# A change to a kernel

A Trainium2 kernel in raw Bass. Each change is traced through the code before it is run; then its result is given, and at the end why.

## The inputs

From the reference program:

~~~python
kernel_name = 'mk_gnn_ffn_d1_gnn_r8_6b59af'
~~~

The reference program's inputs, by name, type and shape:

~~~text
x: float32 [1250, 512]
src: int32 [20000]
dst: int32 [20000]
L0_gnn_Wq: float32 [512, 2048]
L0_gnn_bq: float32 [2048]
L0_gnn_Wk: float32 [512, 2048]
L0_gnn_bk: float32 [2048]
L0_gnn_Wv: float32 [512, 2048]
L0_gnn_bv: float32 [2048]
L0_gnn_Wskip: float32 [512, 2048]
L0_gnn_bskip: float32 [2048]
L0_gnn_Wlin: float32 [2048, 512]
L0_gnn_blin: float32 [512]
L0_gnn_gamma: float32 [512]
L0_gnn_beta: float32 [512]
L0_ffn_and_w1: float32 [160, 160]
L0_ffn_and_b1: float32 [160]
L0_ffn_and_w2: float32 [160, 160]
L0_ffn_and_b2: float32 [160]
L0_ffn_or_w1: float32 [160, 160]
L0_ffn_or_b1: float32 [160]
L0_ffn_or_w2: float32 [160, 160]
L0_ffn_or_b2: float32 [160]
L0_ffn_xor_w1: float32 [160, 160]
L0_ffn_xor_b1: float32 [160]
L0_ffn_xor_w2: float32 [160, 160]
L0_ffn_xor_b2: float32 [160]
~~~

## The kernel

This version passes the check below. Parts that the changes do not touch are left out, as marked.

~~~python
from contextlib import ExitStack
import numpy as np
import concourse.bass as bass
from concourse import mybir
F32 = mybir.dt.float32
F32R = mybir.dt.float32r
BF16 = mybir.dt.bfloat16
F16 = mybir.dt.float16
I32 = mybir.dt.int32
U16 = mybir.dt.uint16
U8 = mybir.dt.uint8
ALU = mybir.AluOpType
ACT = mybir.ActivationFunctionType
AX_X = mybir.AxisListType.X
N = 1250
E = 20000
D = 512
H = 4
P = 128
R = 128
NT = -(-N // R)
# ... lines 22 to 28 left out
NS = -(-N // P)
XW = NS * P
Q = 4
QR = P // Q
HALVES = [(0, NS // 2), (NS // 2, NS)]
LAST_ROWS = N - (NS - 1) * P
# ... lines 35 to 41 left out
BANK = 512
HID = 160
FEAT = 6
OPS = 3
ROW_FEAT = 2 * FEAT
FEAT_ROWS = 3 * OPS * ROW_FEAT
# ... lines 48 to 89 left out
def graph_layer(nc, x, src, dst, weights, bias_cols, blin, gamma, beta, mlp_w1, mlp_w2, mlp_b2, out):
    mats = nc.dram_tensor("products", [2 * H, P, 2, KC, D], F32).ap()
    regrouped = nc.dram_tensor("regrouped", [2, P, Q, NS * QR], F32).ap()
    with ExitStack() as ctx:
# ... lines 94 to 99 left out
        def sem(name):
            return ctx.enter_context(nc.semaphore(name))
# ... lines 102 to 108 left out
        ident = put("ident", [P, P], F32)
# ... lines 110 to 133 left out
        row_mask = put("row_mask", [FEAT_ROWS, 2], F32)
# ... lines 135 to 182 left out
        feat3 = put("feat3", [P, 3, OPS, ROW_FEAT], F32R)
        featT = put("featT", [FEAT_ROWS, R], F32R)
# ... lines 185 to 193 left out
        pT = put("pT", [P, 2, NS, P], F32R)
        y = put("y", [P, 2, NS, D], F32R)
        maskb = put("maskb", [P, N], BF16)
        prob = [put(f"prob{i}", [P, XW], F32) for i in range(2)]
        whole = put("whole", [P, Q, NS, QR], F32)
# ... lines 199 to 203 left out
        w1_parts = put("w1_parts", [FEAT_ROWS, 2, OPS * HID], F32R)
# ... lines 205 to 209 left out
        w1_raw = put("w1_raw", [FEAT_ROWS, 2, OPS * HID], F32)
# ... lines 211 to 213 left out
        ps_s = ctx.enter_context(nc.psum_tensor("ps_s", [P, 3 * BANK], F32))
        ps_t = ctx.enter_context(nc.psum_tensor("ps_t", [P, 2, BANK], F32))
        ps_o = ctx.enter_context(nc.psum_tensor("ps_o", [P, BANK], F32))
        ps_r = ctx.enter_context(nc.psum_tensor("ps_r", [P, 2, BANK], F32))
        wbank = [ps_t[:, 0, :], ps_t[:, 1, :], ps_o[:, :], ps_r[:, 0, :]]
        ps_brow = ps_r[0:4, 1, :]
        ps_uv = ps_s[0:2 * H, BANK:3 * BANK].rearrange("p (a n) -> p a n", a=2)
        ps_uvT = [ps_s[:, BANK * (1 + a):BANK * (1 + a) + KC * 2 * H] for a in range(2)]
        ps_bcast = [ps_s[0:R, 2 * BANK:3 * BANK], ps_r[0:R, 1, :]]
        ps_cd = ps_s[0:R, 0:NT * 2 * H].rearrange("p (t s h) -> p t h s", s=2, h=H)
        ps_cc = ps_s[0:R, NT * 2 * H:NT * 2 * H + H]
        ps_total = ps_s[0:1, BANK:BANK + NT * SUMS]
# ... lines 226 to 238 left out
        prod_out = [sem(f"prod_out{i}") for i in range(KC)]
        dve_step, pool_step, tail_step = sem("dve_step"), sem("pool_step"), sem("tail_step")
        ids_ready, consts_ready = sem("ids_ready"), sem("consts_ready")
        hi_ready = [sem(f"hi_ready{i}") for i in range(2)]
        split_ready = [sem(f"split_ready{i}") for i in range(2)]
        prod_done, prod_hi, prod_free = sem("prod_done"), sem("prod_hi"), sem("prod_free")
        ksplit_ready = sem("ksplit_ready")
        onehot_ready, onehot_used = sem("onehot_ready"), sem("onehot_used")
        packed_ready, count_saved = sem("packed_ready"), sem("count_saved")
        nibbles_ready = sem("nibbles_ready")
        total_done, total_ready, count_final = sem("total_done"), sem("total_ready"), sem("count_final")
        again_ready, again_used, again_saved = sem("again_ready"), sem("again_used"), sem("again_saved")
        ln_var, ln_rstd, xn_ready = sem("ln_var"), sem("ln_rstd"), sem("xn_ready")
        xt_done, xt_hi, xt_free = sem("xt_done"), sem("xt_hi"), sem("xt_free")
        bias_parts, uv_done, uv_saved, uvT_done = (sem("bias_parts"), sem("uv_done"), sem("uv_saved"),
                                                   sem("uvT_done"))
        pads_ready = sem("pads_ready")
        g0_ready, g0_taken = sem("g0_ready"), sem("g0_taken")
        cd_rows_done, cd_rows_saved, cd_done, cd_ready = (sem("cd_rows_done"), sem("cd_rows_saved"),
                                                          sem("cd_done"), sem("cd_ready"))
        brow_done, brow_saved, bcast_done, bcast_saved = (sem("brow_done"), sem("brow_saved"),
                                                          sem("bcast_done"), sem("bcast_saved"))
        skip_done, skip_free = sem("skip_done"), sem("skip_free")
        rot_done, rot_hi, rot_free = sem("rot_done"), sem("rot_hi"), sem("rot_free")
        scores_done, mask_ready, top_ready = sem("scores_done"), sem("mask_ready"), sem("top_ready")
# ... lines 264 to 270 stand in the diff
        xb_ready, res_ready = sem("xb_ready"), sem("res_ready")
        z_mean, z_square, z_rstd, z_scale = sem("z_mean"), sem("z_square"), sem("z_rstd"), sem("z_scale")
        rows_marked, w1_ready = sem("rows_marked"), sem("w1_ready")
        z_low_ready, choice_ready, gate_ready = sem("z_low_ready"), sem("choice_ready"), sem("gate_ready")
        feat_ready, featT_done, featT_ready = sem("feat_ready"), sem("featT_done"), sem("featT_ready")
        hid_done, hid_free = sem("hid_done"), sem("hid_free")
        o_scaled, o_ready = sem("o_scaled"), sem("o_ready")
# ... lines 278 to 283 stand in the diff
            return x_aside[0:R, t, :] if t < X_ASIDE else acc[0:R, t, :]
        def raw(n):
            return early[n - 2] if n in (2, 3) else stage[n % 2]
        def last_use(n):
            h, m = divmod(n, 5)
            return 3 * h + (0, 0, 1, 2, 2)[m]
        t_jobs = {2: [(1, 0), (1, 1)], 3: [(1, 2), (1, 3)], 5: [(2, 0)], 7: [(2, 1)]}
        next_jobs = {NT: [(0, 0), (0, 1)], NT + 1: [(0, 2), (0, 3)]}
        fill = {("y", t): t for t in range(NT - 2)}
        c = NT - 2
        for k in range(NT + 2):
            for job in t_jobs.get(k, []) + next_jobs.get(k, []):
                fill["t", job] = c
                c += 1
            if k < 2:
                fill["y", NT - 2 + k] = c
                c += 1
        LAST_Y = fill["y", NT - 1]
        LAST_T = fill["t", t_jobs[7][-1]]
        def side_fills(last, k):
            jobs = t_jobs.get(k, []) + ([] if last else next_jobs.get(k, []))
            return [(fill["t", job], *job) for job in jobs]
        def t_part(g, part):
            a, w = T_GROUPS[g]
            return ([part], w) if w == 4 else ([2 * part, 2 * part + 1], w)
# ... lines 309 to 313 left out
        at_prob = prob[0][0:R, 0:N]
# ... lines 315 to 323 left out
        def _(sp):
# ... lines 325 to 352 left out
            def regroup(h, d):
                n = NT * h + d
                sp.wait_ge(turned, n + 1)
                to = regrouped[d % 2].rearrange("(r a) q c -> q a r c", r=Q)
                for q in range(Q):
                    part = prob[1][QR * q:QR * q + QR, :].rearrange("p (r c) -> p r c", r=Q)
                    sp.dma_start(to[q], part).then_inc(stored, 16)
                sp.wait_ge(stored, 16 * Q * (n + 1))
                sp.wait_ge(pt_free, 2 * n + 1)
                sp.dma_start(whole[:].rearrange("p q k b -> p (q k b)"),
                             regrouped[d % 2].rearrange("p q c -> p (q c)")).then_inc(whole_in, 16)
            with sp.Fori(0, H - 1) as h:
                for d in range(NT):
                    regroup(h, d)
                    if d == 1:
                        sp.wait_ge(rot_done, rot(h, LAST_Y + 1))
                        sp.dma_start(mbuf[:].bitcast(F32), mats[bass.ds(2 * h + 3, 1)][0]).then_inc(m_in, 16)
                    if d == 7:
                        sp.wait_ge(rot_done, rot(h, LAST_T + 1))
                        sp.dma_start(gbuf[:].bitcast(F32), mats[bass.ds(2 * h + 2, 1)][0]).then_inc(g_in, 16)
            for d in range(2):
                regroup(H - 1, d)
            sp.wait_ge(rot_done, rot(H - 1, LAST_Y + 1))
            sp.dma_start(gamma_bc[0:R, :], gamma.partition_broadcast(R)).then_inc(tail_in, 16)
            sp.dma_start(beta_bc[0:R, :], beta.partition_broadcast(R)).then_inc(tail_in, 16)
            sp.dma_start(w2_bc[0:R, :], mlp_w2.partition_broadcast(R)).then_inc(tail_in, 16)
            sp.dma_start(b2_bc[0:R, :], mlp_b2.partition_broadcast(R)).then_inc(tail_in, 16)
            sp.dma_start(w1_raw[:], mlp_w1).then_inc(tail_in, 16)
            def load_x(t):
                rows = min(R, N - R * t)
                sp.dma_start(xres[t % 2][0:rows, :], x[R * t:R * t + rows, :]).then_inc(xres_in[t % 2], 16)
            def store(t):
                rows = min(R, N - R * t)
                sp.wait_ge(o_ready, t + 1)
                sp.dma_start(out[R * t:R * t + rows, :], acc[0:rows, t, :]).then_inc(out_done, 16)
            load_x(0)
# ... lines 389 to 395 stand in the diff
                sp.wait_ge(res_ready, d - 1)
                load_x(d)
            for t in range(NT - 4, NT):
                store(t)
            sp.wait_ge(out_done, 16 * NT)
        @block.gpsimd
        def _(pool):
            nc.gpsimd.iota(node_id[0:ER, :], [[1, XW]], base=0, channel_multiplier=0,
                           allow_small_or_imprecise_dtypes=True).then_inc(ids_ready, 1)
            nc.gpsimd.memset(ones[:], 1.0).then_inc(pool_step, 1)
            nc.gpsimd.memset(ident[:], 0.0).then_inc(pool_step, 1)
            nc.gpsimd.memset(sel[:], 0.0).then_inc(pool_step, 1)
            nc.gpsimd.memset(eps_pow[:], -0.5).then_inc(pool_step, 1)
            nc.gpsimd.memset(big[:], MASKED).then_inc(pool_step, 1)
            nc.gpsimd.memset(bpad[:].bitcast(F32), 0.0).then_inc(pool_step, 1)
            pool.wait_ge(pool_step, 6)
            nc.gpsimd.affine_select(out=ident[:], in_=ident[:], compare_op=ALU.not_equal, fill=1.0, base=0,
                                    pattern=[[-1, P]], channel_multiplier=1).then_inc(consts_ready, 1)
            nc.gpsimd.iota(bits_w[0:R, :], [[0, 4], [-1, 16]], base=16, channel_multiplier=0,
                           allow_small_or_imprecise_dtypes=True).then_inc(consts_ready, 1)
            nc.gpsimd.iota(nib_id[0:R, :], [[1, 16]], base=int(ROUND), channel_multiplier=0,
                           allow_small_or_imprecise_dtypes=True).then_inc(consts_ready, 1)
            nc.gpsimd.affine_select(out=sel[:, 0, :], in_=sel[:, 0, :], compare_op=ALU.is_ge, fill=1.0,
                                    base=-2, pattern=[[0, R]], channel_multiplier=1).then_inc(consts_ready, 1)
            nc.gpsimd.affine_select(out=sel[:, 1, :], in_=sel[:, 1, :], compare_op=ALU.is_ge, fill=1.0,
# ... lines 421 to 464 left out
            def choice(t):
# ... lines 466 to 471 left out
                nc.gpsimd.tensor_tensor(w[:, 2:3], s_act, w[:, 1:2], ALU.subtract).then_inc(choice_ready, 1)
            def gates(t):
# ... lines 474 to 476 left out
                link(nc.gpsimd.tensor_tensor(s_act, s_act, w[:, 2:3], ALU.subtract))
# ... lines 478 to 510 left out
        def _(act):
            def split_hi(p, odd):
                for n in operands(p):
                    if n % 2 == odd:
# ... lines 515 to 522 left out
                        nc.scalar.activation(opnd[n % 4][0][:], raw(n)[:], ACT.Copy).then_inc(hi_ready[odd], 1)
            def pack_counts(d):
# ... lines 525 to 528 left out
                nc.scalar.activation(packed[0:R, :], ps_s[0:R, 0:NP], ACT.Copy).then_inc(packed_ready, 1)
            def save_counts(d):
                act.wait_ge(nibbles_ready, d + 1)
                planes = count[0:R, d, :].rearrange("p (b two n) -> p two b n", two=2, n=NP)
                for half in range(2):
                    digits = nibble[half][0:R, :].bitcast(U8).rearrange("p (n b) -> p b n", b=4)
                    nc.scalar.activation(planes[:, half], digits[:, 0:PLANES // 2, :], ACT.Copy,
                                         accum_out=planesum[0:R, d, half:half + 1]).then_inc(count_saved, 1)
                top_byte = packed[0:R, :].bitcast(U8).rearrange("p (n b) -> p b n", b=4)[:, 3, :]
                nc.scalar.activation(spill[0:R, :], top_byte, ACT.Copy,
                                     accum_out=planesum[0:R, d, 2:3]).then_inc(count_saved, 1)
            def save_product_hi(p, i):
                h, kind = divmod(p, 3)
                if kind == K_PROD:
                    if h == 0:
                        act.wait_ge(prod_done, 4 * p + i + 1)
                        act.wait_ge(prod_free, 4 * p + i)
                        nc.scalar.activation(acc[:, i, :], wbank[bank_of("P", p, i)], ACT.Copy).then_inc(prod_free, 1)
                    if h == H - 1:
                        act.wait_ge(prod_free, 4 * p + i + 1)
                        act.wait_ge(prod_out[i], 32 * H)
                        nc.scalar.activation(prod[0][:, i, :], acc[:, i, :], ACT.Copy).then_inc(prod_hi, 1)
# ... lines 551 to 554 left out
                nc.scalar.activation(prod[0][:, i, :], wbank[bank_of("P", p, i)],
                                     ACT.Copy).then_inc(prod_hi, 1)
            def turned_hi(t):
                act.wait_ge(xt_done, t + 1)
                nc.scalar.activation(xT[0][:, :, R * t:R * t + R],
                                     wbank[bank_of("T", t)].rearrange("p (k r) -> p k r", k=KC),
                                     ACT.Copy).then_inc(xt_hi, 1)
# ... lines 562 to 566 left out
            for k in range(KC):
                for n in range(2):
                    act.wait_ge(first_in[n][k], 16)
                    nc.scalar.activation(opnd[n][0][:, k, :], stage[n][:, k, :], ACT.Copy).then_inc(first_hi, 1)
# ... lines 571 to 581 left out
                    split_hi(p + 1, 0)
                if i == 1 and 1 < p <= NT + 1:
                    save_counts(p - 2)
                if i == KC - 1 and 0 < p <= NT:
                    pack_counts(p - 1)
                for t, slot in NORMED:
                    if slot == (p, i):
                        norm_x(t)
            def mask(d):
                nc.scalar.activation(maskb[0:R, :], count[0:R, d, 0:N], ACT.Relu, scale=-MASKED,
                                     bias=big[0:R, 0:1]).then_inc(mask_ready, 1)
            def rotating_hi(h, local, kind, a):
                r = rot(h, local)
                act.wait_ge(rot_done, r + 1)
                if kind == "y":
                    nc.scalar.activation(y[:, 0, a, :], ps_r[:, local % 2, :], ACT.Copy).then_inc(rot_hi, 1)
                    return
                parts, w = t_part(*a)
                for j, c in enumerate(parts):
                    ins = nc.scalar.activation(t_slice(0, c, a[0]), t_bank(local, a[0], j), ACT.Identity,
                                               bias=g0_now[:, c:c + 1])
                ins.then_inc(rot_hi, 1)
            def whole_high(h, d, g):
                a, b = HALVES[g]
                act.wait_ge(whole_in, 16 * (NT * h + d + 1))
# ... lines 607 to 612 stand in the diff
                nc.scalar.activation(at_prob, at_prob, ACT.Exp, scale=SCALE,
                                     bias=nbias[0:R, d:d + 1]).then_inc(exp_done, 1)
            def next_mask(h, d):
                act.wait_ge(top_ready, NT * h + d + 2)
                mask((d + 1) % NT)
            def h_squares(t):
                act.wait_ge(acc_ready, NT * H + t + 1)
                nc.scalar.activation(mv[0:R, t, 0:1], stats[0:R, t, 0:1], ACT.Copy, scale=1.0 / D).then_inc(h_mean, 1)
                act.wait_ge(h_mean, t + 1)
                nc.scalar.activation(junk[0:R, :], acc[0:R, t, :], ACT.Square, scale=-1.0, bias=mv[0:R, t, 0:1],
                                     accum_out=stats[0:R, t, 1:2]).then_inc(h_square, 1)
            def z_squares(t):
                act.wait_ge(res_ready, t + 1)
                nc.scalar.activation(mv[0:R, t, 1:2], stats[0:R, t, 2:3], ACT.Copy, scale=1.0 / D).then_inc(z_mean, 1)
                act.wait_ge(z_mean, t + 1)
                nc.scalar.activation(junk[0:R, :], acc[0:R, t, :], ACT.Square, scale=-1.0, bias=mv[0:R, t, 1:2],
                                     accum_out=stats[0:R, t, 3:4]).then_inc(z_square, 1)
            def scale_rows(t):
                act.wait_ge(z_scale, t + 1)
                act.wait_ge(z_low_ready, t + 1)
                nc.scalar.activation(acc[0:R, t, :], acc[0:R, t, :], ACT.Identity, scale=stats[0:R, t, 4:5],
# ... lines 634 to 640 stand in the diff
            act.wait_ge(g0_ready, 1)
            take_g0(0)
            for c in range(KC):
                rotating_hi(0, c - KC, "t", (0, c))
            act.wait_ge(count_final, 1)
            mask(0)
            def head(h):
                for t in range(NT - 2):
                    rotating_hi(h, t, "y", t)
                for d in range(NT + 2):
                    if d < NT:
                        exponentials(h, d)
                        next_mask(h, d)
                    if d == NT:
                        take_g0(h + 1)
                    for local, g, half in side_fills(False, d):
                        rotating_hi(h, local, "t", (g, half))
                    if d < 2:
                        rotating_hi(h, fill["y", NT - 2 + d], "y", NT - 2 + d)
                    if 0 <= d - 1 < NT:
                        for g in range(2):
                            whole_high(h, d - 1, g)
            def last_head(h):
                for t in range(NT - 2):
                    rotating_hi(h, t, "y", t)
                for d in range(NT):
                    exponentials(h, d)
                    if d >= 3:
                        scale_rows(d - 3)
                    if d < NT - 1:
                        next_mask(h, d)
                    for local, g, half in side_fills(True, d):
                        rotating_hi(h, local, "t", (g, half))
                    if d < 2:
                        rotating_hi(h, fill["y", NT - 2 + d], "y", NT - 2 + d)
                    if d >= 1:
                        whole_high(h, d - 1, 0)
                    if d >= 3:
                        feat_copy(d - 3)
                    if d >= 1:
                        whole_high(h, d - 1, 1)
# ... lines 682 to 689 stand in the diff
                z_squares(NT - 2)
                scale_rows(NT - 2)
                feat_copy(NT - 2)
                h_squares(NT - 1)
                z_squares(NT - 1)
                scale_rows(NT - 1)
                feat_copy(NT - 1)
            with act.Fori(0, H - 1) as h:
                head(h)
            last_head(H - 1)
        @block.vector
        def _(dve):
            steps = [0]
            def link(ins):
                steps[0] += 1
                ins.then_inc(dve_step, 1)
                dve.wait_ge(dve_step, steps[0])
            def split_lo(p, odd):
                for n in operands(p):
                    if n % 2 == odd:
                        dve.wait_ge(hi_ready[odd], n // 2)
                        nc.vector.tensor_tensor(opnd[n % 4][1][:], raw(n)[:], opnd[n % 4][0][:].bitcast(F32),
                                                ALU.subtract).then_inc(split_ready[odd], 1)
            def onehots(some):
# ... lines 714 to 732 left out
            def skip_lo(i):
                dve.wait_ge(prod_hi, 8 * H + i + 1)
                nc.vector.tensor_tensor(prod[1][:, i, :], acc[:, i, :], prod[0][:, i, :].bitcast(F32),
                                        ALU.subtract).then_inc(ksplit_ready, 1)
            def save_product(p, some):
                h, kind = divmod(p, 3)
                for i in some:
# ... lines 740 to 744 left out
                        nc.vector.tensor_tensor(a, wbank[bank_of("P", p, i)], a, ALU.add).then_inc(prod_free, 1)
                        continue
                    dve.wait_ge(prod_hi, 4 * (2 * h + kind) + i + 1)
                    ins = nc.vector.tensor_tensor(prod[1][:, i, :], wbank[bank_of("P", p, i)], prod[0][:, i, :].bitcast(F32),
                                                  ALU.subtract)
                    ins.then_inc(prod_free, 1)
            def edge_places():
# ... lines 752 to 757 left out
                link(nc.vector.tensor_scalar(place, place, ROUND, None, ALU.subtract))
# ... lines 759 to 771 left out
            def turned_lo(t):
                dve.wait_ge(xt_hi, t + 1)
                nc.vector.tensor_tensor(xT[1][:, :, R * t:R * t + R],
                                        wbank[bank_of("T", t)].rearrange("p (k r) -> p k r", k=KC),
                                        xT[0][:, :, R * t:R * t + R].bitcast(F32),
                                        ALU.subtract).then_inc(xt_free, 1)
# ... lines 778 to 782 left out
            for k in range(KC):
                for n in range(2):
                    dve.wait_ge(first_hi, 2 * k + n + 1)
                    nc.vector.tensor_tensor(opnd[n][1][:, k, :], stage[n][:, k, :], opnd[n][0][:, k, :].bitcast(F32),
                                            ALU.subtract).then_inc(first_lo, 1)
            dve.wait_ge(early_in[1], 16)
            dve.wait_ge(consts_ready, 1)
            for k in range(KC):
                diagonal = early[1][:, k, P * k:P * k + P]
                ins = nc.vector.tensor_tensor(diagonal, diagonal, ident[:], ALU.add)
# ... lines 793 to 795 left out
            for b in range(4):
# ... lines 797 to 804 left out
                link(nc.vector.tensor_tensor(lo, both, hi.bitcast(F32), ALU.subtract))
# ... lines 806 to 809 left out
            for job in JOBS:
# ... lines 811 to 818 left out
                if p == LAST_G + 2 and i == 0:
# ... lines 820 to 825 left out
                    nc.vector.tensor_tensor(u_parts[:, :, 1, :], u_full[:], u_parts[:, :, 0, :].bitcast(F32),
                                            ALU.subtract).then_inc(g0_ready, 1)
# ... lines 828 to 843 left out
                if p == 3 * H - 1:
# ... lines 845 to 847 left out
                    if i == 2:
                        dve.wait_ge(cd_rows_done, 1)
                        dve.wait_ge(split_ready[1], 5 * H // 2 - 1)
                        nc.vector.tensor_copy(cd_rows, ps_s[0:2 * H, 0:XW]).then_inc(cd_rows_saved, 1)
# ... lines 852 to 864 left out
            nc.vector.tensor_scalar(bytesum[:, SUMS - 1:], bytesum[:, SUMS - 1:], 1.0e6, None,
                                    ALU.mult).then_inc(pt_free, 1)
            dve.wait_ge(pt_free, 1)
# ... lines 868 to 878 left out
            with dve.If(missed > 0):
                for d in range(NT):
# ... lines 881 to 891 left out
                    nc.vector.tensor_reduce(rowsum[0:R, d:d + 1], ps_s[0:R, 0:N], AX_X, ALU.add)
                    nc.vector.tensor_copy(count[0:R, d, 0:N], ps_s[0:R, 0:N]).then_inc(again_saved, 1)
# ... lines 894 to 897 left out
            for t in range(NT):
                dve.wait_ge(skip_done, t + 1)
                bank = ps_o[0:R, :] if t % 2 == 0 else ps_r[0:R, 0, :]
# ... lines 901 to 903 left out
                nc.vector.tensor_tensor(acc[0:R, t, :], acc[0:R, t, :], srow_bc[0:R, :],
                                        ALU.add).then_inc(acc_ready, 1)
            def rotating_lo(h, local, kind, a):
                dve.wait_ge(rot_hi, rot(h, local) + 1)
                if kind == "y":
                    nc.vector.tensor_tensor(y[:, 1, a, :], ps_r[:, local % 2, :],
                                            y[:, 0, a, :].bitcast(F32), ALU.subtract).then_inc(rot_free, 1)
# ... lines 911 to 913 left out
                for j, c in enumerate(parts):
                    ins = nc.vector.scalar_tensor_tensor(
                        out=t_slice(1, c, g), in0=t_bank(local, g, j),
                        scalar=g0_col(head, c), in1=t_slice(0, c, g).bitcast(F32),
                        op0=ALU.add, op1=ALU.subtract)
                ins.then_inc(rot_free, 1)
            def peaks(h, d):
# ... lines 921 to 923 left out
                if d:
                    dve.wait_ge(turned, n)
                nc.vector.memset(total[:], 0.0)
                nc.vector.tensor_tensor_reduce(at_prob, ps_s[0:R, 0:N], maskb[0:R, :], 1.0, -0.1 * MASKED,
                                               ALU.subtract, ALU.max, top[0:R, d:d + 1]).then_inc(top_ready, 1)
# ... lines 929 to 932 left out
                nc.vector.tensor_scalar(nbias[0:R, d:d + 1], cd_col(h, d), shift[0:R, d:d + 1],
                                        SCALE, ALU.subtract, ALU.mult).then_inc(nbias_ready, 1)
            def weigh(h, d):
                n = NT * h + d
                dve.wait_ge(exp_done, n + 1)
                nc.vector.tensor_tensor_reduce(at_prob, at_prob, count[0:R, d, 0:N], 1.0, 0.0, ALU.mult, ALU.add,
                                               zsum[0:R, d:d + 1]).then_inc(prob_ready, 1)
                dve.wait_ge(prob_ready, n + 1)
                nc.vector.tensor_scalar(zcl[0:R, d:d + 1], zsum[0:R, d:d + 1], 1.0e-30, None,
                                        ALU.max).then_inc(zcl_ready, 1)
                dve.wait_ge(zcl_ready, n + 1)
                nc.vector.reciprocal(zinv[0:R, d:d + 1], zcl[0:R, d:d + 1]).then_inc(zinv_ready, 1)
            def turn(h, d):
                if d:
                    dve.wait_ge(stored, 16 * Q * (NT * h + d))
                blocks = prob[0][:].rearrange("p (k r b) -> p r k b", r=Q, b=QR)
                nc.vector.transpose(prob[1][:].rearrange("p (r k b) -> p r k b", r=Q, b=QR),
                                    blocks).then_inc(turned, 1)
            def half_low(h, d, g):
                a, b = HALVES[g]
                dve.wait_ge(pt_hi, 2 * (NT * h + d) + g + 1)
                nc.vector.tensor_tensor(pT[:, 1, a:b, :].rearrange("p k (q b) -> p k q b", q=Q),
                                        whole[:, :, a:b, :].rearrange("p q k b -> p k q b"),
                                        pT[:, 0, a:b, :].rearrange("p k (q b) -> p k q b", q=Q).bitcast(F32),
                                        ALU.subtract).then_inc(pt_free, 1)
# ... lines 958 to 963 stand in the diff
                dve.wait_ge(zinv_ready, n + 1)
                total_out = {"accum_out": stats[0:R, d, 0:1]} if last else {}
                nc.vector.scalar_tensor_tensor(out=acc[0:R, d, :], in0=out_bank(d, last)[0:R, :], scalar=zinv[0:R, d:d + 1],
                                               in1=acc[0:R, d, :], op0=ALU.mult, op1=ALU.add,
                                               **total_out).then_inc(acc_ready, 1)
            tails = [0]
            def chain(ins):
                tails[0] += 1
                ins.then_inc(tail_step, 1)
                dve.wait_ge(tail_step, tails[0])
            def split_w1():
                dve.wait_ge(tail_in, 5 * 16)
                dve.wait_ge(rows_marked, 1)
                chain(nc.vector.memset(feats[0:R].bitcast(F32), 0.0))
                chain(nc.vector.memset(feats[0:R, 0:2, ROW_FEAT - 2:].bitcast(F32), 1.0))
                chain(nc.vector.tensor_copy(w1_parts[:], w1_raw[:]))
                chain(nc.vector.tensor_tensor(w1_raw[:], w1_raw[:], w1_parts[:].bitcast(F32), ALU.subtract))
                chain(nc.vector.tensor_scalar(w1_parts[:], w1_parts[:].bitcast(F32), row_mask[:, 1:2], None,
                                              ALU.mult))
                nc.vector.scalar_tensor_tensor(out=w1_parts[:], in0=w1_raw[:], scalar=row_mask[:, 0:1],
                                               in1=w1_parts[:].bitcast(F32), op0=ALU.mult,
                                               op1=ALU.add).then_inc(w1_ready, 1)
            def centre(t):
                dve.wait_ge(h_mean, t + 1)
                if t:
                    dve.wait_ge(res_ready, t)
                chain(nc.vector.scalar_tensor_tensor(out=centred[0:R, :], in0=acc[0:R, t, :], scalar=mv[0:R, t, 0:1],
                                                     in1=gamma_bc[0:R, :], op0=ALU.subtract, op1=ALU.mult))
# ... lines 992 to 997 left out
            def features(t):
                z = z_low[t % 2]
                dve.wait_ge(z_rstd, t + 1)
                nc.vector.tensor_scalar(z[0:R, :], acc[0:R, t, 0:Z_LOW], mv[0:R, t, 1:2], rstd[0:R, t:t + 1],
                                        ALU.subtract, ALU.mult).then_inc(z_low_ready, 1)
# ... lines 1003 to 1010 left out
                nc.vector.tensor_tensor(feats[0:R, 2, 4:10].rearrange("p (r f) -> p r f", r=2),
                                        flags.broadcast_to([R, 2, 3]),
                                        feats[0:R, 0, 4:10].rearrange("p (r f) -> p r f", r=2).bitcast(F32),
                                        ALU.subtract)
# ... lines 1015 to 1021 left out
                nc.vector.tensor_tensor(feat3[0:R],
# ... lines 1023 to 1047 left out
            link(nc.vector.memset(prob[0][:, N:XW], 0.0))
            def head(h):
                for t in range(NT - 2):
                    rotating_lo(h, t, "y", t)
                for d in range(NT + 2):
                    if d < NT:
                        peaks(h, d)
                        weigh(h, d)
                        turn(h, d)
# ... lines 1057 to 1064 left out
            def last_head(h):
                for t in range(NT - 2):
                    rotating_lo(h, t, "y", t)
                for d in range(NT - 1):
                    peaks(h, d)
                    if d >= 3:
                        features(d - 3)
                    weigh(h, d)
                    turn(h, d)
                    for local, g, half in side_fills(True, d):
                        rotating_lo(h, local, "t", (g, half, h))
                    if d < 2:
                        rotating_lo(h, fill["y", NT - 2 + d], "y", NT - 2 + d)
                    if d >= 2:
                        add_out(h, d - 2, True)
                    if d >= 1:
                        whole_low(h, d - 1)
                    if d == 2:
                        split_w1()
                        dve.wait_ge(w1_ready, 1)
                    if d >= 2:
                        centre(d - 2)
                        residual(d - 2)
                    if d >= 3:
                        dots(d - 3)
                        results(d - 3)
# ... lines 1091 to 1097 stand in the diff
                centre(NT - 3)
# ... lines 1099 to 1108 stand in the diff
                features(NT - 2)
                add_out(h, NT - 1, True)
                centre(NT - 1)
                results(NT - 3)
                residual(NT - 1)
                dots(NT - 2)
                features(NT - 1)
                results(NT - 2)
                dots(NT - 1)
                results(NT - 1)
            with dve.Fori(0, H - 1) as h:
                head(h)
            last_head(H - 1)
        @block.tensor
        def _(pe):
            def mm3(out_, a, b, start, stop):
                nc.tensor.matmul(out_, a[0], b[0], start=start, stop=False)
                nc.tensor.matmul(out_, a[0], b[1], start=False, stop=False)
                return nc.tensor.matmul(out_, a[1], b[0], start=False, stop=stop)
            def bank_free(*job):
                before = JOBS.index(job) - KC
                if before >= 0 and JOBS[before][0] == "T":
                    pe.wait_ge(xt_free, JOBS[before][1] + 1)
                elif before >= 0:
                    pe.wait_ge(prod_free, KC * JOBS[before][1] + JOBS[before][2] + 1)
# ... lines 1134 to 1163 left out
            def turn_x(t):
                bank_free("T", t)
                pe.wait_ge(xn_ready, t + 1)
                for k in range(KC):
                    ins = nc.tensor.transpose(wbank[bank_of("T", t)][:, R * k:R * k + R],
                                              x_tile(t)[:, P * k:P * k + P], ident[0:R, 0:R])
# ... lines 1170 to 1190 left out
            def cd_by_rows():
# ... lines 1192 to 1194 left out
                for c, w in COLS[0:2] + [(COLS[2][0], XW - COLS[2][0])]:
                    for k in range(KC):
                        for s in range(2):
                            ins = nc.tensor.matmul(ps_s[0:2 * H, c:c + w],
# ... lines 1199 to 1202 left out
            def count_part(d, i):
                if d and i == 0:
                    pe.wait_ge(packed_ready, d)
                for t in quarter(window(d), i):
                    pe.wait_ge(onehot_ready, t + 1)
                    a = R * windows_of(t).index(d)
                    nc.tensor.matmul(ps_s[0:R, 0:NP], onehot_dst[t % RING][0:ER, a:a + R],
# ... lines 1210 to 1213 left out
            for job in JOBS[KC:]:
# ... lines 1215 to 1219 left out
                if p == LAST_G + 1 and i == KC - 1:
                    pe.wait_ge(uv_saved, 1)
                    for a in range(2):
                        for k in range(KC):
                            ins = nc.tensor.transpose(ps_uvT[a][:, 2 * H * k:2 * H * k + 2 * H],
                                                      uv_rows[:, a, P * k:P * k + P], ident[0:2 * H, 0:2 * H])
                    ins.then_inc(uvT_done, 1)
            pe.wait_ge(cd_rows_saved, 1)
            for t in range(NT):
                ins = nc.tensor.transpose(ps_s[0:R, 2 * H * t:2 * H * t + 2 * H], cd_rows[:, R * t:R * t + R],
                                          ident[0:2 * H, 0:2 * H])
                if t < 2:
                    ins.then_inc(out_ps, 1)
# ... lines 1233 to 1239 left out
            def skip_tile(t):
                if t >= 2:
                    pe.wait_ge(skip_free, t - 1)
                o = ps_o[0:R, :] if t % 2 == 0 else ps_r[0:R, 0, :]
# ... lines 1244 to 1253 left out
            with pe.If(missed > 0):
                pe.wait_ge(bcast_saved, 2)
                for d in range(NT):
                    if d:
                        pe.wait_ge(again_saved, d)
                    def step(t, start, stop):
                        pe.wait_ge(again_ready, ET * d + t + 1)
                        for c, w in COLS:
                            ins = nc.tensor.matmul(ps_s[0:R, c:c + w], onehot_dst[0][0:ER, 0:R],
# ... lines 1263 to 1277 left out
                    for k in range(KC):
                        ins = mm3(t_bank(local, g, j),
                                  [gbuf[:, s, k, P * c:P * c + P] for s in range(2)],
                                  [xT[s][:, k, a:a + cols] for s in range(2)], k == 0, k == KC - 1)
                ins.then_inc(rot_done, 1)
            def values(h, local, t):
                pe.wait_ge(rot_free, rot(h, local) - 1)
                for k in range(KC):
                    ins = mm3(ps_r[:, local % 2, :], [xT[s][:, k, P * t:P * t + P] for s in range(2)],
                              [mbuf[:, s, k, :] for s in range(2)], k == 0, k == KC - 1)
                ins.then_inc(rot_done, 1)
            def scores(h, d, cols):
                n = NT * h + d
                if cols[0] == 0:
                    pe.wait_ge(top_ready, n + 1)
                    if d == 0:
                        pe.wait_ge(rot_free, rot(h, 0))
                    if d in (4, 8):
                        pe.wait_ge(rot_free, rot(h, fill["t", t_jobs[d - 1][-1]] + 1))
                for c, w in [COLS[i] for i in cols]:
                    for k in range(KC):
                        ins = mm3(ps_s[:, c:c + w], [tT[:, s, k, T_SLOT[d], :] for s in range(2)],
                                  [xT[s][:, k, c:c + w] for s in range(2)], k == 0, k == KC - 1)
                if cols[-1] == len(COLS) - 1:
                    ins.then_inc(scores_done, 1)
# ... lines 1303 to 1309 stand in the diff
                pe.wait_ge(featT_ready, t + 1)
                for r in range(2):
                    if t:
# ... lines 1313 to 1318 stand in the diff
                if not last or d < NT - 2:
                    pe.wait_ge(acc_ready, NT + n)
                if d == 0:
                    pe.wait_ge(rot_free, rot(h, LAST_Y + 1))
                for t in range(NS):
                    if t == HALVES[1][0]:
                        pe.wait_ge(pt_free, 2 * n + 3)
                    if t in turns:
                        turn_features(turns[t])
                    if t in hids:
                        hidden(hids[t])
                    ins = mm3(out_bank(d, last), [pT[:, s, t, :] for s in range(2)],
                              [y[:, s, t, :] for s in range(2)], t == 0, t == NS - 1)
                    if t in (HALVES[0][1] - 1, NS - 1):
                        ins.then_inc(out_ps, 1)
            pe.wait_ge(g_in, 16)
            pe.wait_ge(skip_free, NT)
            pe.wait_ge(brow_saved, 1)
            for c in range(KC):
                score_side(0, c - KC, 0, c, first=c < 2)
            pe.wait_ge(bcast_saved, 2)
            pe.wait_ge(cd_ready, 1)
            pe.wait_ge(count_final, 1)
            def head(h):
                pe.wait_ge(m_in, 16 * (h + 1))
                for t in range(NT - 2):
                    values(h, t, t)
                for d in range(NT + 2):
                    if d < NT:
                        scores(h, d, [0, 1, 2])
                    for local, g, part_ in side_fills(False, d):
                        if g == 0:
                            pe.wait_ge(g_in, 16 * (h + 2))
                        score_side(h, local, g, part_)
                    if d < 2:
                        values(h, fill["y", NT - 2 + d], NT - 2 + d)
                    if d >= 2:
                        outputs(h, d - 2)
            def last_head(h):
                pe.wait_ge(m_in, 16 * (h + 1))
                for t in range(NT - 2):
                    values(h, t, t)
                for d in range(NT):
                    scores(h, d, [0])
                    if d >= 4:
                        hidden(d - 4)
                    scores(h, d, [1, 2])
                    for local, g, part_ in side_fills(True, d):
                        score_side(h, local, g, part_)
# ... lines 1368 to 1374 stand in the diff
                    turn_features(t)
                    hidden(t)
            with pe.Fori(0, H - 1) as h:
                head(h)
            last_head(H - 1)
_INS = ["x", "src", "dst", "Wq", "Wk", "Wv", "Wlin", "Wskip", "biases", "blin", "gamma", "beta", "mlp_w1",
        "mlp_w2", "mlp_b2"]
def kernel(**inputs):
    import concourse.bacc as _bacc
    from concourse.bass_utils import run_bass_kernel_spmd as _run
    def g(name):
        return np.ascontiguousarray(inputs[name])
    def rows_first(w):
        return np.ascontiguousarray(w.reshape(H, KC, P, D).transpose(0, 2, 1, 3))
    ops = ("and", "or", "xor")
    w1 = [g(f"L0_ffn_{o}_w1") for o in ops]
    b1 = [g(f"L0_ffn_{o}_b1") for o in ops]
    feats = np.zeros((3, OPS, ROW_FEAT, 2, OPS, HID), np.float32)
    for o in range(OPS):
        for r in range(2):
            feats[:, o, r:4:2, r, o, :] = np.stack([w1[o][i] for i in (0, 1)])
            feats[:, o, 4 + 3 * r:7 + 3 * r, r, o, :] = np.stack([w1[o][i] for i in (46, 44, 45)])
            feats[:, o, 10 + r, r, o, :] = b1[o]
    arrays = {
        "x": g("x"),
# ... lines 1400 to 1411 left out
        "mlp_w1": feats.reshape(FEAT_ROWS, 2, OPS * HID),
# ... lines 1413 to 1423 left out
~~~

## The check

Each version is built for the chip and then run in the instruction-level simulator with its race detector on. The run must end, and the outputs must be finite and agree with the reference within bounds. A version can fail by a data race, a semaphore race, a deadlock, NaN or inf, wrong values, a read of memory that it has not written, or a refusal by the build. The simulator fills memory that was never written with NaN and refuses most reads of bytes that still belong to an earlier tile. The race detector takes semaphore waits and drains, with what follows from them, as order. Queue order serves between TensorE's matmuls and transposes, except in the row-tile case below; on another engine it does not order a compute instruction's write after an earlier compute instruction's read, whatever the distance. It also counts as data races, when nothing orders them, two engines on one PSUM bank and 32-partition quadrant, reads included; two matmuls from different row tiles of one tiling mode into one bank and quadrant; and two Pool instructions in which different Q7 cores both read or both write the same 16 partitions, the cores being counted from each operand's start partition. A wait on an engine's compute instruction covers its earlier compute instructions. Most reads of SBUF or PSUM bytes last written under another tensor's name are refused, padding included.

## Change 1, to the kernel above

~~~diff
--- before.py
+++ after.py
@@ -264,7 +264,7 @@
         shift_ready, nbias_ready, exp_done = sem("shift_ready"), sem("nbias_ready"), sem("exp_done")
         prob_ready, zcl_ready, zinv_ready = sem("prob_ready"), sem("zcl_ready"), sem("zinv_ready")
         pt_hi, pt_free = sem("pt_hi"), sem("pt_free")
-        turned = sem("turned")
+        turned, last_turned = sem("turned"), sem("last_turned")
         stored, whole_in = sem("stored"), sem("whole_in")
         out_ps, acc_ready = sem("out_ps"), sem("acc_ready")
         h_mean, h_square, h_rstd = sem("h_mean"), sem("h_square"), sem("h_rstd")
@@ -278,6 +278,8 @@
         block = ctx.enter_context(nc.Block())
         ps_feat = ps_s[0:FEAT_ROWS, NS * P:NS * P + R]
         ps_hid = [ps_t[0:R, r, 0:OPS * HID] for r in range(2)]
+        def feat_bank(t):
+            return ps_o[0:FEAT_ROWS, 0:R] if t >= NT - 3 else ps_feat
         def out_bank(d, last):
             return ps_r[:, d - (NT - 2), :] if last and d >= NT - 2 else ps_o[:, :]
         def x_tile(t):
@@ -389,7 +391,8 @@
             for d in range(2, NT):
                 if d >= 4:
                     store(d - 4)
-                regroup(H - 1, d)
+                if d < NT - 1:
+                    regroup(H - 1, d)
                 if d == 2:
                     sp.wait_ge(w1_ready, 1)
                     load_x(1)
@@ -607,6 +610,14 @@
                 act.wait_ge(out_ps, 2 * (NT * h + d) + g + 1)
                 nc.scalar.activation(pT[:, 0, a:b, :].rearrange("p k (q b) -> p k q b", q=Q),
                                      whole[:, :, a:b, :].rearrange("p q k b -> p k q b"), ACT.Copy).then_inc(pt_hi, 1)
+            def last_high(h, g):
+                a, b = HALVES[g]
+                act.wait_ge(last_turned, 1)
+                act.wait_ge(out_ps, 2 * (NT * h + NT - 1) + g + 1)
+                if g:
+                    act.wait_ge(pt_free, 2 * NT * H)
+                nc.scalar.activation(pT[:, 0, a:b, :].rearrange("p k r -> p (k r)"), ps_s[:, P * a:P * b],
+                                     ACT.Copy).then_inc(pt_hi, 1)
             def exponentials(h, d):
                 n = NT * h + d
                 act.wait_ge(nbias_ready, n + 1)
@@ -634,7 +645,7 @@
                                      bias=nmr[0:R, t:t + 1]).then_inc(o_scaled, 1)
             def feat_copy(t):
                 act.wait_ge(featT_done, t + 1)
-                nc.scalar.activation(featT[:], ps_feat, ACT.Copy).then_inc(featT_ready, 1)
+                nc.scalar.activation(featT[:], feat_bank(t), ACT.Copy).then_inc(featT_ready, 1)
             def take_g0(h):
                 nc.scalar.activation(g0_now[:], g0_row(h), ACT.Copy).then_inc(g0_taken, 1)
                 act.wait_ge(g0_taken, h + 1)
@@ -682,8 +693,8 @@
                     if d >= 2:
                         h_squares(d - 2)
                         z_squares(d - 2)
-                whole_high(h, NT - 1, 0)
-                whole_high(h, NT - 1, 1)
+                last_high(h, 0)
+                last_high(h, 1)
                 scale_rows(NT - 3)
                 h_squares(NT - 2)
                 feat_copy(NT - 3)
@@ -958,6 +969,12 @@
             def whole_low(h, d):
                 for g in range(2):
                     half_low(h, d, g)
+            def last_low(h, g):
+                a, b = HALVES[g]
+                dve.wait_ge(pt_hi, 2 * (NT * h + NT - 1) + g + 1)
+                nc.vector.tensor_tensor(pT[:, 1, a:b, :].rearrange("p k r -> p (k r)"), ps_s[:, P * a:P * b],
+                                        pT[:, 0, a:b, :].rearrange("p k r -> p (k r)").bitcast(F32),
+                                        ALU.subtract).then_inc(pt_free, 1)
             def add_out(h, d, last):
                 n = NT * h + d
                 dve.wait_ge(out_ps, 2 * (n + 2))
@@ -1091,7 +1108,6 @@
                 peaks(h, NT - 1)
                 features(NT - 4)
                 weigh(h, NT - 1)
-                turn(h, NT - 1)
                 half_low(h, NT - 2, 0)
                 add_out(h, NT - 3, True)
                 half_low(h, NT - 2, 1)
@@ -1099,10 +1115,10 @@
                 dots(NT - 4)
                 residual(NT - 3)
                 results(NT - 4)
-                half_low(h, NT - 1, 0)
+                last_low(h, 0)
                 features(NT - 3)
                 add_out(h, NT - 2, True)
-                half_low(h, NT - 1, 1)
+                last_low(h, 1)
                 centre(NT - 2)
                 residual(NT - 2)
                 dots(NT - 3)
@@ -1303,7 +1319,9 @@
             def turn_features(t):
                 pe.wait_ge(top_ready, min(NT * (H - 1) + t + 3, NT * H - 1) + 2)
                 pe.wait_ge(feat_ready, t + 1)
-                nc.tensor.transpose(ps_feat, feat3[0:R].rearrange("p s o f -> p (s o f)").bitcast(F32),
+                if t >= NT - 3:
+                    pe.wait_ge(acc_ready, NT * H + NT - 2)
+                nc.tensor.transpose(feat_bank(t), feat3[0:R].rearrange("p s o f -> p (s o f)").bitcast(F32),
                                     ident[0:R, 0:R]).then_inc(featT_done, 1)
             def hidden(t):
                 pe.wait_ge(w1_ready, 1)
@@ -1313,6 +1331,13 @@
                         pe.wait_ge(hid_free, 2 * t + r - 1)
                     nc.tensor.matmul(ps_hid[r], featT[:], w1_parts[:, r, :], start=True,
                                      stop=True).then_inc(hid_done, 1)
+            def turn_last():
+                pe.wait_ge(prob_ready, NT * H)
+                pe.wait_ge(featT_ready, NT - 3)
+                for t in range(NS):
+                    ins = nc.tensor.transpose(ps_s[:, P * t:P * t + R], prob[0][0:R, P * t:P * t + P],
+                                              ident[0:R, 0:R])
+                ins.then_inc(last_turned, 1)
             def outputs(h, d, last=False, turns={}, hids={}):
                 n = NT * h + d
                 pe.wait_ge(pt_free, 2 * n + 2)
@@ -1368,7 +1393,8 @@
                     if d < 2:
                         values(h, fill["y", NT - 2 + d], NT - 2 + d)
                     if d >= 2:
-                        outputs(h, d - 2, True, {NS - 1: d - 3} if d >= 3 else {})
+                        outputs(h, d - 2, True, {NS - 1 if d < NT - 1 else NS - 2: d - 3} if d >= 3 else {})
+                turn_last()
                 outputs(h, NT - 2, True, {}, {1: NT - 4})
                 outputs(h, NT - 1, True, {2: NT - 3}, {5: NT - 3})
                 for t in range(NT - 2, NT):
~~~

### Trace

1. Hunks in order:
 - New semaphore `last_turned`.
 - `feat_bank(t)`: `ps_o[0:108, 0:128]` for t >= 7, otherwise `ps_feat`.
 - SP: `regroup(H - 1, 9)` is dropped.
 - ACT: `last_high` reads `ps_s`, writes `pT[:, 0]` and increments `pt_hi`. `feat_copy` reads `feat_bank(t)`. The tail calls `last_high` instead of `whole_high`.
 - DVE: `last_low` reads `ps_s` and `pT[:, 0]`, writes `pT[:, 1]` and increments `pt_free`. `turn(h, 9)` is removed, and two `half_low` calls become `last_low`.
 - PE: `turn_features` gets a wait on `acc_ready` for t >= 7 and the new bank. `turn_last` is new. At d = 9 the turn slot moves from 9 to 8, and `turn_last()` precedes the last two outputs.

2. Constants: NT = NS = 10, H = 4, R = P = 128, XW = 1280, FEAT_ROWS = 108, halves (0,5) and (5,10). `ps_s` holds 1536 fp32 columns in three banks. `ps_feat` is columns 1280 to 1407, in bank 2. `turn_last` writes columns 0 to 1279, in banks 0 to 2. No output tile crosses a bank, since 128 divides 512.

3. Is the layout the same as the removed route? The old one split a column as k*128 + r*32 + b, transposed 32x32 blocks, and moved partition quarters by DMA, so pT[j, k, row] = prob[row, 128k + j]. The new transpose of `prob[0][0:R, 128t:128t+128]` puts prob[row, 128t+j] at partition j, column 128t + row. `pT[:, 0, a:b, :]` flattened as "p (k r)" is column 128k + row. These match. The operands are F32 in SBUF with an F32 identity and F32 PSUM. Columns 1250 to 1279 come from `memset(prob[0][:, N:XW], 0.0)`, and the rest from exp and weigh.

4. Does `turn_last` read finished data? `pe.wait_ge(prob_ready, NT * H)` needs 40. `weigh` adds one per n, so the 40th is n = 39. That DVE instruction follows `peaks(h, 9)`, so the scores in `ps_s` have been read. Nothing printed writes `prob[0]` later. Whether a left-out tensor shares those bytes is not shown.

5. Could bank 2 still be read by `feat_copy(6)`? PE turns features at d = 3..9 for t = 0..6. `featT_ready >= 7` means seven copies, t = 0..6, are complete. Later turns use `ps_o`. This one closes.

6. Does that wait make a cycle?
 - ACT at d = 9 runs `exponentials(9)`, `scale_rows(6)`, `whole_high(8, 0)`, then `feat_copy(6)`.
 - `out_ps` starts at 2 from `if t < 2: ins.then_inc(out_ps, 1)`. `whole_high(8, 0)` needs 77 = 2 + 74 + 1, the first half of outputs(7), which PE issues before slot 8.
 - `whole_in` 16 * 39 = 624 comes from regroup(8), which is kept.
 - `turn_features(6)` at slot 8 needs `top_ready` min(39, 39) + 2 = 41. `scores` waits for n + 1 before n, so the count starts at 1 and peaks(39) brings it to 41.
 - `feat_ready` 7 comes from `features(NT - 4)` right after that peak. Its square and residual belong to the previous trip.
 
 PE thus reaches `turn_last`, and ACT reaches `feat_copy(6)`, without each other's later work.

7. The first half of `pT`. `last_high(h, 0)` waits for `out_ps` 2*39 + 1 = 79, which is 2 + 2*38 + 1, the first half of outputs(8). `outputs(8)` itself waited for `pt_free` 78 = 1 + 76 + 1, so `half_low(8, 0)` has finished reading. `pt_hi` then becomes 79, and `last_low(h, 0)` waits for exactly 79. It brings `pt_free` to 80.

8. The second half, and the shared bank. Half 0 covers columns 0 to 639 (banks 0, 1); half 1 covers 640 to 1279 (banks 1, 2). Could ACT read bank 1 for half 1 while DVE reads it for half 0? The Trainium skill's PSUM page counts read against read in one bank and quadrant as a collision. `if g: act.wait_ge(pt_free, 2 * NT * H)` needs 80, and the count before `last_low(0)` is 1 + 78 = 79. The 80th is `last_low(0)` itself, so the reads are ordered. `last_low(1)` waits for `pt_hi` 80, which is `last_high(1)`. `out_ps` 80 means outputs(8) is done with the second half. PE writes were ended by `last_turned`, raised by the last transpose; matmuls complete in order.

9. The tail for deadlock.
 - DVE: `weigh(9)`, `half_low(8,0)`, `add_out(7)`, `half_low(8,1)`, `centre(7)`, `dots(6)`, `residual(7)`, `results(6)`, `last_low(0)`.
 - `dots(6)` needs hidden(6), at slot 1 of outputs(8), after `turn_last`. Both of `turn_last`'s waits are met earlier.
 - ACT needs `acc_ready` 48 and residual(7), then does `last_high(0)`. DVE reaches residual(7) without it.
 - `features(7)` needs the z square of 7, before `last_high(0)`.
 - `add_out(8)` needs `out_ps` 80; `last_low(1)` needs `last_high(1)`, which needs `last_low(0)`, already behind.
 - outputs(9) needs `pt_free` 80, and 81 at slot 5 from `last_low(1)`.
 
 There is no loop.

10. `ps_o` for features 7 to 9. outputs(8) and outputs(9) go to `ps_r`, so the last accumulation in `ps_o` is outputs(7), read by `add_out(7)`. `acc_ready` starts at 10 from the skip tiles, so n = 37 gives 48, and the new wait is `NT * H + NT - 2` = 48. `turn_features(8)` follows hidden(7), whose `featT_ready` 8 covers the ACT copy; the same holds for 9. The transpose's clearing of written bits in `ps_o` hurts no open group.

11. The removed turn and regroup: `peaks(9)` needs `turned` 39, still reached. Nothing printed waits for `turned` 40, `stored` 2560 or `whole_in` 640. On SP, `load_x(9)` still waits for `res_ready` 8 and the stores are untouched. Left-out lines are not judged.

12. Legality: `last_low` has one PSUM input and one SBUF input and an F32R output, 640 elements each. The ACT copy reads PSUM over two banks, as `peaks` already reads `ps_s` across three. Transposes use all 128 rows, so no row tiles differ. One more semaphore is added; the exact total is not shown.

13. The riskiest access is the bank 1 read by `last_high(h, 1)` beside `last_low(h, 0)`; the `pt_free` wait at 80 closes it. Layout, counts and tail order all agree, so the forecast is that the version passes.

Verdict before the run: it passes the check (chance of passing: 88 in 100).

### Result

The version passed the check. It also gave the right result on a Trainium2 chip.

## Why change 1 passed

A near version failed with a data race:

~~~text
PsumBankConflict: PSUM bank conflict (core 0): Activation READ(ps_s) and the earlier DVE READ(ps_s) both use PSUM bank 1, partitions 0-31, and nothing orders them: the earlier instruction is DVE instruction #1236 and engine Activation is only synchronized with DVE instructions through #1230.
Prior Instruction I-4101 : DVE TensorTensor wait:S[pt_hi]>=79 out=[dt.float32r@pT_147_set+1280:[[2560, 128], [1, 640]]] in=[dt.float32@ps_s_set:[[1536, 128], [1, 640]], dt.float32@pT_147_set:[[2560, 128], [1, 640]]] op=AluOpType.subtract  update:S[pt_free]++1
[cut]
~~~

From that version to this one:

~~~diff
--- before.py
+++ after.py
@@ -615,4 +615,6 @@
                 act.wait_ge(last_turned, 1)
                 act.wait_ge(out_ps, 2 * (NT * h + NT - 1) + g + 1)
+                if g:
+                    act.wait_ge(pt_free, 2 * NT * H)
                 nc.scalar.activation(pT[:, 0, a:b, :].rearrange("p k r -> p (k r)"), ps_s[:, P * a:P * b],
                                      ACT.Copy).then_inc(pt_hi, 1)
~~~

The most fragile place is PSUM bank 1 of `ps_s`. Half 0 covers columns 0 to 639 (banks 0 and 1) and half 1 covers columns 640 to 1279 (banks 1 and 2). `last_low(h, 0)` on DVE and `last_high(h, 1)` on ACT therefore both read bank 1.

The `last_turned` and `out_ps` waits order ACT against TensorE and, through TensorE's own waits, only against DVE instructions before `last_low(h, 0)`. The new `act.wait_ge(pt_free, 2 * NT * H)` needs 80. The count is 79 after `half_low(h, NT - 2, 1)`, and `last_low(h, 0)` makes it 80, so the ACT read starts after the DVE read ends.

The near version lacks exactly those two lines. Its message names a DVE TensorTensor with `wait:S[pt_hi]>=79` that reads 640 columns of `ps_s` from its start, which is `last_low(h, 0)`. It also names an Activation read of `ps_s` in bank 1 that nothing orders; that is `last_high(h, 1)`. The deciding rule, that two engines may not read one bank and quadrant unordered, stands in the check, the message and the Trainium skill's PSUM page, which reports read-against-read collisions on trn2. The near version on a chip: not run.

The wait makes no cycle: `last_low(h, 0)` needs `pt_hi` 79, which `last_high(h, 0)` supplies first.

The trace in hindsight. The forecast was right. Step 8 decided it: it found the shared bank 1 and counted `pt_free` as 79 before and 80 after `last_low(h, 0)`, which is the pair in the near version's message. Recounted and confirmed: `out_ps` 77, 79 and 80, `pt_free` 78, 80 and 81, `acc_ready` 48, `top_ready` 41. Step 9 rests in part on left-out lines, since the waits inside `dots`, and the producer of `z_rstd` for `features`, are not printed. The pass settles those for the simulator, together with the open doubts of step 4 (other tensors over the bytes of `prob[0]`), step 11 (unseen waits on the removed turn) and step 12 (the semaphore total).

To carry over. When a change makes ACT and DVE read an operand straight from PSUM in halves, compare the halves with the 512-column banks. Where a bank holds parts of both halves, find the wait that orders one engine's read of one half against the other engine's read of the other.
